# A change to a kernel

A Trainium2 kernel in Tile for eight cores. Each change is traced through the code before it is run; then its result is given, and at the end why.

## The inputs

From the reference program:

~~~python
kernel_name = 'mk_cond_seq_d2_seqx_r2_e56039'
~~~

The reference program's inputs, by name, type and shape, before any split over the cores:

~~~text
x: bfloat16 [8, 1024, 512]
cond_1024: bfloat16 [8, 512]
L0_cond_Wqkv: bfloat16 [512, 1536]
L0_cond_bqkv: bfloat16 [1536]
L0_cond_Wproj: bfloat16 [512, 512]
L0_cond_bproj: bfloat16 [512]
L0_cond_W1: bfloat16 [512, 2048]
L0_cond_b1: bfloat16 [2048]
L0_cond_W2: bfloat16 [2048, 512]
L0_cond_b2: bfloat16 [512]
L0_cond_Wt: bfloat16 [512, 3072]
L0_cond_bt: bfloat16 [3072]
L0_cond_g1: bfloat16 [512]
L0_cond_be1: bfloat16 [512]
L0_cond_g2: bfloat16 [512]
L0_cond_be2: bfloat16 [512]
L1_cond_w_proj: bfloat16 [1024, 512]
L1_cond_b_proj: bfloat16 [1024]
L1_cond_rms_weight: bfloat16 [512]
~~~

## The kernel

This version passes the check below. Lines that stand in the diff are not repeated here, as marked.

~~~python
from collections import deque
import concourse.bass as bass
from concourse import mybir
from concourse.masks import make_identity
BF = mybir.dt.bfloat16
F32 = mybir.dt.float32
# ... lines 7 to 13 stand in the diff
def input_shard_spec():
    return {
        "x": (("core_a", "core_b", "hbm"), None, None),
        "cond_1024": (("core_a", "core_b", "hbm"), None),
    }
def kernel(tc, ins, outs):
    nc = tc.nc
    out = outs[0]
    g = lambda n: ins["L0_cond_" + n]
    l1 = lambda n: ins["L1_cond_" + n]
    x_d = ins["x"][0]
    c_d = ins["cond_1024"]
    PE, SC = mybir.EngineType.PE, mybir.EngineType.Activation
    from contextlib import ExitStack
    es = ExitStack()
    with es:
        P = es.enter_context(tc.sbuf_pool(name="const", bufs=1))
        pt_pool = es.enter_context(tc.sbuf_pool(name="pt", bufs=6))
        w2b = es.enter_context(tc.sbuf_pool(name="work2", bufs=2))
        w1b = es.enter_context(tc.sbuf_pool(name="work1", bufs=1))
        sm = es.enter_context(tc.sbuf_pool(name="small", bufs=4))
        U = es.enter_context(tc.sbuf_pool(name="union", bufs=1))
        KB = 1024
        O_WT, O_WQKV, O_HT, O_XB, O_XN, O_WPJ, O_WL = 0, 24 * KB, 36 * KB, 44 * KB, 52 * KB, 56 * KB, 60 * KB
        O_WQ = 68 * KB
        ps_s = es.enter_context(tc.psum_pool(name="ps_s", bufs=3))
        ps_o = es.enter_context(tc.psum_pool(name="ps_o", bufs=1))
# ... lines 41 to 78 stand in the diff
        for i, ap in enumerate(
# ... lines 80 to 91 stand in the diff
        nc.vector.tensor_copy(idf[:], idb[:])
        mhalf = P.tile([128, 8], F32, name="mhalf")
        nc.vector.memset(mhalf[:], -0.5)
        onesf = P.tile([128, 128], F32, name="onesf")
        nc.vector.memset(onesf[:], 1.0)
        vaug = P.tile([128, 8, 16, 33], BF, name="vaug")
        nc.vector.memset(vaug[:, :, :, 32:33], 1.0)
# ... lines 99 to 108 stand in the diff
            nc.vector.tensor_scalar(sc1[:], th[:], 0.5, 0.5, op0=ALU.mult, op1=ALU.add)
# ... lines 110 to 116 stand in the diff
                        nc.tensor.matmul(
                            ps[:, n : n + 1],
                            wt[:, k, j * 128 : (j + 1) * 128],
                            sc[:, k : k + 1],
                            start=(k == 0),
                            stop=(k == 3),
                        )
            def mod_coef(ps, j0, gn, bn, nm):
                sh = sm.tile([128, 4], F32, name="sh" + nm)
                nc.vector.tensor_tensor(sh[:], ps[:, 0:4], col("bt", j0, 4), op=ALU.add)
                s1 = sm.tile([128, 4], F32, name="s1" + nm)
                nc.vector.tensor_tensor(s1[:], ps[:, 4:8], col("bt", j0 + 4, 4), op=ALU.add)
                nc.vector.tensor_scalar(s1[:], s1[:], 1.0, None, op0=ALU.add)
                a = P.tile([128, 4], F32, name="a" + nm)
                nc.vector.tensor_tensor(a[:], s1[:], col(gn, 0, 4), op=ALU.mult)
                b = P.tile([128, 4], F32, name="b" + nm)
                nc.vector.tensor_tensor(b[:], s1[:], col(bn, 0, 4), op=ALU.mult)
                nc.vector.tensor_tensor(b[:], b[:], sh[:], op=ALU.add)
# ... lines 135 to 141 stand in the diff
                for i, s in enumerate(srcs):
                    st = sm.tile([128, 6], F32, name="st", tag="st")
                    nc.vector.bn_stats(st[:], s)
                    nc.vector.bn_aggr(mv[:, i, :], st[:])
                ve = sm.tile([128, 4], F32, name="ve" + nm, tag="ve")
                nc.vector.tensor_scalar(ve[:, 0:n], mv[:, 0:n, 1], 1e-5, None, op0=ALU.add)
                rs = sm.tile([128, 4], F32, name="rs" + nm, tag="rs")
                nc.gpsimd.tensor_tensor(rs[:, 0:n], ve[:, 0:n], mhalf[:, 0:n], op=ALU.pow)
                return mv, rs
# ... lines 151 to 164 stand in the diff
                        k = kp * 2 + kk
                        pb = s[:, kk, :].bitcast(BF)
                        for i in range(4):
                            nc.tensor.transpose(
                                pb[:, i * 128 : (i + 1) * 128],
                                xn[:, i, k * 128 : (k + 1) * 128], idb[:],
                            )
                        dst = hT[:, k, G * 512 : (G + 1) * 512]
                        if kk == 0:
                            nc.vector.tensor_scalar(
                                dst, pb[:, 0:512], a1[:, k : k + 1], b1m[:, k : k + 1],
                                op0=ALU.mult, op1=ALU.add,
                            )
                        else:
                            nc.scalar.activation(
                                dst, pb[:, 0:512], ACT.Identity,
                                bias=b1m[:, k : k + 1], scale=a1[:, k : k + 1],
                            )
            def dps():
                return ps_d.tile([128, 512], F32, name="d", tag="d")
            def qk_proj(dst, ft, G, ps=None):
                ps = dps() if ps is None else ps
                for k in range(4):
                    nc.tensor.matmul(
                        ps, wqkv[:, k, ft * 128 : (ft + 1) * 128],
                        hT[:, k, G * 512 : (G + 1) * 512], start=(k == 0), stop=(k == 3),
                    )
                nc.vector.tensor_scalar(
                    dst[:, G * 512 : (G + 1) * 512], ps, col("bqkv", ft), None, op0=ALU.add
                )
            def v_proj(t, ps=None):
                ps = dps() if ps is None else ps
                for k in range(4):
                    nc.tensor.matmul(
                        ps, hT[:, k, t * 128 : (t + 1) * 128], wqkv[:, k, 1024:1536],
                        start=(k == 0), stop=(k == 3),
                    )
# ... lines 202 to 221 stand in the diff
                    for k in range(4):
                        nc.tensor.matmul(
                            ps[:], scb[:, k, :], wt[:, k, c0 : c0 + 512],
                            start=(k == 0), stop=(k == 3),
                        )
                    nc.vector.tensor_tensor(dst, ps[:], bcs[:, bi, :], op=ALU.add)
                return f
            bvb = P.tile([128, 4, 128], BF, name="bvb")
            def f_bv():
                nc.gpsimd.tensor_copy(
                    bvb[:], col("bqkv", 8, 4).unsqueeze(2).to_broadcast([128, 4, 128])
                )
                ps = dps()
                for k in range(4):
# ... lines 236 to 252 stand in the diff
                nc.vector.tensor_reduce(
                    am[:], cb, axis=AX.X, op=ALU.max, apply_absolute_value=True
                )
                nc.vector.tensor_scalar(am[:], am[:], EPS_Q, None, op0=ALU.max)
                ivs = P.tile([128, 1], F32, name="ivs")
                nc.vector.tensor_scalar(ivs[:], am[:], 1.0 / 127.0, None, op0=ALU.mult)
                scl = P.tile([128, 1], F32, name="scl")
                nc.vector.reciprocal(scl[:], am[:])
# ... lines 261 to 279 stand in the diff
                )
# ... lines 281 to 321 stand in the diff
            def run_fill(p, budget):
# ... lines 323 to 373 stand in the diff
                    for k in range(4):
                        nc.tensor.matmul(
                            ps[:], onT[:, k, qs * 128 : (qs + 1) * 128], wps[:, k, :],
# ... lines 377 to 409 stand in the diff
                            gT[:, hh * 8 : hh * 8 + 8, 0:Q], h1[:, hh * 8 : hh * 8 + 8, 0:Q], ACT.Gelu
                        )
                def f_w2(qs, part):
                    if part == 0:
                        st["ps"] = dps()
                    ps = st["ps"]
                    for k in range(part * 4, part * 4 + 4):
                        nc.tensor.matmul(
                            ps[:], gT[:, k, qs * 128 : (qs + 1) * 128], w2s[:, k, :],
                            start=(k == 0), stop=(k == 15),
                        )
                    if part == 3:
                        tk = t0 + qs
                        x2 = U.tile([128, 512], F32, name=f"x2_{tk}", offset=O_WL + (tk % 2) * 2 * KB)
                        nc.vector.tensor_tensor(x2[:], ps[:], x1b[:, qs, :], op=ALU.add)
                        jk = w2b.tile([128, 512], BF, name="jk", tag="jk")
                        ms = sm.tile([128, 1], F32, name="ms", tag="ms")
                        nc.vector.scalar_tensor_tensor(
                            jk[:], x2[:], 1.0 / 512.0, x2[:], op0=ALU.mult, op1=ALU.mult,
                            accum_out=ms[:],
                        )
                        nc.vector.tensor_scalar(ms[:], ms[:], 1e-6, None, op0=ALU.add)
                        inv = sm.tile([128, 1], F32, name="inv", tag="inv")
                        nc.gpsimd.tensor_tensor(inv[:], ms[:], mhalf[:, 0:1], op=ALU.pow)
                        y = U.tile([128, 512], F32, name=f"y_{tk}", offset=O_WL + 4 * KB + (tk % 2) * 2 * KB)
                        nc.vector.scalar_tensor_tensor(
                            y[:], x2[:], inv[:], wrow, op0=ALU.mult, op1=ALU.mult
                        )
                        yo = U.tile([128, 512], BF, name=f"yo_{tk}", offset=O_WQ + (tk % 2) * KB)
                        nc.vector.tensor_tensor(yo[:], y[:], srow, op=ALU.add)
                        every = U.tile([128, 8, 512], BF, name=f"every_{tk}", offset=O_WT + (tk % 3) * 8 * KB)
                        with tc.collective(
                            replica_groups=[list(range(8))], shared_outs=[every[:]], sems=1
                        ) as cc:
                            (recv,) = cc.sems
                            inc = cc.remote_dma_broadcast_einops(
                                every[:], yo[:], remote_sem=recv, repeat="R p f -> S p R f"
                            )
                            cc.wait_inc(recv, inc, acquire=[every[:]])
# ... lines 449 to 463 stand in the diff
            periods = []
            for ci, (q0, Q) in enumerate(CHUNKS):
                kpb = max(1, 512 // Q)
                for j in range(4):
                    for kb in range(8 // kpb):
                        periods.append((ci, j, kb, kpb))
            on_tiles = {}
            o_ps = {}
            SCALE = 32.0**-0.5
            def emit_qk(p):
                ci, j, kb, kpb = periods[p]
                q0, Q = CHUNKS[ci]
                res = []
                for pr in range(2):
                    s = stile()
                    for hh in range(2):
                        h = pr * 2 + hh
                        for i in range(kpb):
                            kt = kb * kpb + i
                            nc.tensor.matmul(
                                s[:, hh, i * Q : (i + 1) * Q],
                                kT[j][32 * h : 32 * h + 32, kt * 128 : (kt + 1) * 128],
                                qT[j][32 * h : 32 * h + 32, q0 : q0 + Q],
                                start=True, stop=True,
                            )
                    res.append(s)
                return res
            def emit_exp(p, ss):
                ci, j, kb, kpb = periods[p]
                q0, Q = CHUNKS[ci]
                W = Q * kpb
                res = []
                for s in ss:
                    pt = pt_pool.tile([128, 2, 512], BF, name="pt", tag="pt")
                    nc.scalar.activation(pt[:, :, 0:W], s[:, :, 0:W], ACT.Exp, scale=SCALE)
                    res.append(pt)
                return res
            def emit_av(p, pts):
                ci, j, kb, kpb = periods[p]
# ... lines 503 to 509 stand in the diff
                    for qs in range(nq):
                        for h in range(4):
                            nc.tensor.matmul(
                                o[:, qs, h, :],
                                pts[h // 2][:, h % 2, i * Q + qs * 128 : i * Q + (qs + 1) * 128],
                                vaug[:, kt, 4 * j + h, :],
                                start=(kt == 0 and qs == 0 and h == 0), stop=(kt == 7),
                                skip_group_check=True,
# ... lines 518 to 526 stand in the diff
                        o[:, 0:nq, :, 0:32],
                        rec[:, 0:nq, :].unsqueeze(3).to_broadcast([128, nq, 4, 32]),
                        op=ALU.mult,
                    )
                    if j == 3:
                        mlp_chunk(ci, p + 1, ci == len(CHUNKS) - 1)
            NP = len(periods)
            ss = emit_qk(0)
            prev = None
            for p in range(NP):
                run_fill(p, 0.0)
                nss = emit_qk(p + 1) if p + 1 < NP else None
                pts = emit_exp(p, ss)
# ... lines 540 to 545 stand in the diff
~~~

## The check

Each version is built for the chip and then run in the instruction-level simulator with its race detector on. The run must end, and the outputs must be finite and agree with the reference within bounds. A version can fail by a data race, a semaphore race, a deadlock, NaN or inf, wrong values, a read of memory that it has not written, or a refusal by the build. The simulator fills memory that was never written with NaN and refuses most reads of bytes that still belong to an earlier tile. Tile gives a tile its slot at its first write; tiles of one tag take their slots in the order in which the code first writes them, while other ready work may be reordered; a deadlock over slots is found when the kernel is built.

## Change 1, to the kernel above

~~~diff
--- before.py
+++ after.py
@@ -7,7 +7,7 @@
 ALU = mybir.AluOpType
 ACT = mybir.ActivationFunctionType
 AX = mybir.AxisListType
-CHUNKS = [(0, 384), (384, 256), (640, 256), (896, 128)]
+CHUNKS = [(0, 256), (256, 256), (512, 256), (768, 128), (896, 128)]
 MAGIC = 12582912.0
 EPS_Q = 1e-5
 FILL_NS = 930.0
@@ -41,38 +41,39 @@
         ps_d = es.enter_context(tc.psum_pool(name="ps_d", bufs=1))
         def stile():
             return ps_s.tile([128, 2, 512], F32, name="s", tag="s")
-        rows = P.tile([80, 128], BF, name="rows")
+        rows = P.tile([48, 128], BF, name="rows")
+        rows2 = P.tile([40, 128], BF, name="rows2")
         R = {}
-        off = 0
-        def ld_rows(name, ap, n, eng):
-            nonlocal off
-            eng.dma_start(out=rows[off : off + n, :], in_=ap.rearrange("(a p) -> a p", p=128))
-            R[name] = off
-            off += n
+        def ld_rows(tile_, base, name, ap, off, n):
+            nc.sync.dma_start(
+                out=tile_[off : off + n, :], in_=ap.rearrange("(a p) -> a p", p=128)
+            )
+            R[name] = base + off
         xb = U.tile([128, 8, 512], BF, name="xb", offset=O_XB)
         x_t = x_d.rearrange("(t p) f -> p t f", p=128)
         wt = U.tile([128, 4, 3072], BF, name="wt", offset=O_WT)
         wt_t = g("Wt").rearrange("(k p) n -> p k n", p=128)
         wqkv = U.tile([128, 4, 1536], BF, name="wqkv", offset=O_WQKV)
         wqkv_t = g("Wqkv").rearrange("(k p) n -> p k n", p=128)
-        ld_rows("c", c_d[0], 4, nc.sync)
-        nc.sync.dma_start(out=xb[:, 0:4, :], in_=x_t[:, 0:4, :])
-        ld_rows("bt", g("bt"), 24, nc.scalar)
-        nc.scalar.dma_start(out=wt[:, :, 0:1024], in_=wt_t[:, :, 0:1024])
-        ld_rows("g1", g("g1"), 4, nc.gpsimd)
-        ld_rows("be1", g("be1"), 4, nc.gpsimd)
-        ld_rows("bqkv", g("bqkv"), 12, nc.gpsimd)
-        ld_rows("g2", g("g2"), 4, nc.gpsimd)
-        ld_rows("be2", g("be2"), 4, nc.gpsimd)
-        ld_rows("b1", g("b1"), 16, nc.gpsimd)
-        ld_rows("bp1", l1("b_proj"), 8, nc.gpsimd)
-        NR = off
+        nc.sync.dma_start(out=xb[:, 0:2, :], in_=x_t[:, 0:2, :])
+        ld_rows(rows, 0, "c", c_d[0], 0, 4)
+        nc.sync.dma_start(out=xb[:, 2:4, :], in_=x_t[:, 2:4, :])
+        nc.sync.dma_start(out=wt[:, :, 0:1024], in_=wt_t[:, :, 0:1024])
+        ld_rows(rows, 0, "bt", g("bt"), 4, 24)
+        ld_rows(rows, 0, "g1", g("g1"), 28, 4)
+        ld_rows(rows, 0, "be1", g("be1"), 32, 4)
+        ld_rows(rows, 0, "bqkv", g("bqkv"), 36, 12)
         nc.sync.dma_start(out=wqkv[:, :, 0:1024], in_=wqkv_t[:, :, 0:1024])
-        nc.sync.dma_start(out=xb[:, 4:8, :], in_=x_t[:, 4:8, :])
+        nc.sync.dma_start(out=xb[:, 4:6, :], in_=x_t[:, 4:6, :])
+        nc.sync.dma_start(out=xb[:, 6:8, :], in_=x_t[:, 6:8, :])
         nc.sync.dma_start(out=wqkv[:, :, 1024:1536], in_=wqkv_t[:, :, 1024:1536])
-        rmsw = P.tile([4, 128], BF, name="rmsw")
-        nc.sync.dma_start(out=rmsw[:], in_=l1("rms_weight").rearrange("(a p) -> a p", p=128))
-        nc.sync.dma_start(out=wt[:, :, 1024:3072], in_=wt_t[:, :, 1024:3072])
+        ld_rows(rows2, 48, "g2", g("g2"), 0, 4)
+        ld_rows(rows2, 48, "be2", g("be2"), 4, 4)
+        ld_rows(rows2, 48, "b1", g("b1"), 8, 16)
+        ld_rows(rows2, 48, "bp1", l1("b_proj"), 24, 8)
+        ld_rows(rows2, 48, "rmsw", l1("rms_weight"), 32, 4)
+        nc.sync.dma_start(out=wt[:, :, 1024:2048], in_=wt_t[:, :, 1024:2048])
+        nc.sync.dma_start(out=wt[:, :, 2048:3072], in_=wt_t[:, :, 2048:3072])
         wpj = U.tile([128, 4, 512], BF, name="wpj", offset=O_WPJ)
         nc.sync.dma_start(out=wpj[:], in_=g("Wproj").rearrange("(k p) n -> p k n", p=128))
         bcs = P.tile([128, 5, 512], BF, name="bcs")
@@ -80,12 +81,12 @@
             [g("bt")[1024:1536], g("bt")[2560:3072], g("bproj"), g("b2"), c_d[0]]
         ):
             nc.sync.dma_start(out=bcs[:, i, :], in_=ap[0:512].partition_broadcast(128))
+        wl = U.tile([128, 8, 512], BF, name="wl", offset=O_WL)
+        nc.sync.dma_start(out=wl[:], in_=l1("w_proj").rearrange("(a p) n -> p a n", p=128))
         w1 = P.tile([128, 4, 2048], BF, name="w1")
         nc.sync.dma_start(out=w1[:], in_=g("W1").rearrange("(k p) n -> p k n", p=128))
         w2 = P.tile([128, 16, 512], BF, name="w2")
         nc.sync.dma_start(out=w2[:], in_=g("W2").rearrange("(k p) n -> p k n", p=128))
-        wl = U.tile([128, 8, 512], BF, name="wl", offset=O_WL)
-        nc.sync.dma_start(out=wl[:], in_=l1("w_proj").rearrange("(a p) n -> p a n", p=128))
         idb = P.tile([128, 128], BF, name="idb")
         make_identity(nc, idb[:])
         idf = P.tile([128, 128], F32, name="idf")
@@ -99,10 +100,13 @@
         with tc.manual_schedule(engines={PE, SC}):
             tps = stile()
             rps = tps[:, 0, :].bitcast(BF)
-            nc.tensor.transpose(rps[:, 0:NR], rows[0:NR, :], idb[0:NR, 0:NR])
-            cols = P.tile([128, 80], F32, name="cols")
-            nc.vector.tensor_copy(cols[:, 0:NR], rps[:, 0:NR])
-            col = lambda n, i=0, m=1: cols[:, R[n] + i : R[n] + i + m]
+            nc.tensor.transpose(rps[:, 0:48], rows[:, :], idb[0:48, 0:48])
+            cols = P.tile([128, 48], F32, name="cols")
+            cols2 = P.tile([128, 36], F32, name="cols2")
+            nc.vector.tensor_copy(cols[:], rps[:, 0:48])
+            def col(n, i=0, m=1):
+                r = R[n] + i
+                return cols[:, r : r + m] if r < 48 else cols2[:, r - 48 : r - 48 + m]
             th = sm.tile([128, 4], F32, name="th")
             nc.scalar.activation(th[:], col("c", 0, 4), ACT.Tanh, scale=0.5)
             sc1 = sm.tile([128, 4], F32, name="sc1")
@@ -110,7 +114,7 @@
             sc = P.tile([128, 4], BF, name="sc")
             nc.vector.tensor_tensor(sc[:], sc1[:], col("c", 0, 4), op=ALU.mult)
             scb = P.tile([128, 4, 128], BF, name="scb")
-            nc.vector.tensor_copy(scb[:], sc[:].unsqueeze(2).to_broadcast([128, 4, 128]))
+            nc.gpsimd.tensor_copy(scb[:], sc[:].unsqueeze(2).to_broadcast([128, 4, 128]))
             def tp_cols(ps, js):
                 for n, j in enumerate(js):
                     for k in range(4):
@@ -135,7 +139,6 @@
                 return a, b
             tp1 = stile()[:, 0, :]
             tp_cols(tp1, range(0, 8))
-            a1, b1m = mod_coef(tp1, 0, "g1", "be1", "m1")
             def ln_stats(srcs, nm):
                 n = len(srcs)
                 mv = sm.tile([128, 4, 2], F32, name="mv" + nm, tag="mv")
@@ -151,14 +154,20 @@
             hT = U.tile([128, 4, 1024], BF, name="hT", offset=O_HT)
             qT = [P.tile([128, 1024], BF, name=f"qT{j}") for j in range(4)]
             kT = [P.tile([128, 1024], BF, name=f"kT{j}") for j in range(4)]
-            def ln1_group(G):
-                mv, rs = ln_stats([xb[:, 4 * G + i, :] for i in range(4)], f"g{G}")
-                xn = U.tile([128, 4, 512], BF, name=f"xn{G}", offset=O_XN)
-                for i in range(4):
+            xns = {}
+            def ln1_norm(G, pr):
+                if pr == 0:
+                    xns[G] = U.tile([128, 4, 512], BF, name=f"xn{G}", offset=O_XN)
+                xn = xns[G]
+                ts = [4 * G + 2 * pr, 4 * G + 2 * pr + 1]
+                mv, rs = ln_stats([xb[:, t, :] for t in ts], f"g{G}{pr}")
+                for i, t in enumerate(ts):
                     nc.vector.tensor_scalar(
-                        xn[:, i, :], xb[:, 4 * G + i, :], mv[:, i, 0:1], rs[:, i : i + 1],
+                        xn[:, 2 * pr + i, :], xb[:, t, :], mv[:, i, 0:1], rs[:, i : i + 1],
                         op0=ALU.subtract, op1=ALU.mult,
                     )
+            def ln1_tr(G):
+                xn = xns[G]
                 for kp in range(2):
                     s = stile()
                     for kk in range(2):
@@ -202,20 +211,56 @@
                 nc.vector.tensor_copy(
                     vaug[:, t, :, 0:32], ps.rearrange("p (h d) -> p h d", d=32)
                 )
-            ln1_group(0)
+            ln1_norm(0, 0)
+            ln1_norm(0, 1)
+            a1, b1m = mod_coef(tp1, 0, "g1", "be1", "m1")
+            ln1_tr(0)
             s = stile()
             qk_proj(kT[0], 4, 0, s[:, 0, :])
             qk_proj(qT[0], 0, 0, s[:, 1, :])
-            ln1_group(1)
+            ln1_norm(1, 0)
+            ln1_norm(1, 1)
+            for t in range(0, 4, 2):
+                s = stile()
+                v_proj(t, s[:, 0, :])
+                v_proj(t + 1, s[:, 1, :])
+            ln1_tr(1)
+            qk_proj(kT[0], 4, 1)
             xr = P.tile([128, 8, 512], F32, name="xr")
-            rw = P.tile([128, 4, 512], F32, name="rw")
-            gate1, gate2, wrow, srow = (rw[:, i, :] for i in range(4))
-            r1 = P.tile([128, 2, 512], F32, name="r1")
+            rw = P.tile([128, 2, 512], F32, name="rw")
+            wrow, srow = (rw[:, i, :] for i in range(2))
+            gb = P.tile([128, 2, 512], BF, name="gb")
+            gate1, gate2 = (gb[:, i, :] for i in range(2))
+            r1 = P.tile([128, 2, 512], BF, name="r1")
+            wps = P.tile([128, 4, 512], BF, name="wps")
+            b1c = P.tile([128, 16], F32, name="b1c")
+            w2s = w2
             a2b = {}
+            def f_rows2():
+                ps = dps()
+                pb = ps[:].bitcast(BF)
+                nc.tensor.transpose(pb[:, 0:36], rows2[0:36, :], idb[0:36, 0:36])
+                nc.vector.tensor_copy(cols2[:], pb[:, 0:36])
             def f_mod2():
                 ps = dps()
                 tp_cols(ps, range(12, 20))
-                a2b["a"], a2b["b"] = mod_coef(ps, 12, "g2", "be2", "m2")
+                a2, b2 = mod_coef(ps, 12, "g2", "be2", "m2")
+                b2b = P.tile([128, 4], BF, name="b2b")
+                nc.vector.tensor_copy(b2b[:], b2[:])
+                a2b["a2"], a2b["b2b"] = a2, b2b
+            def f_w1bias():
+                ps = dps()
+                for f in range(16):
+                    for k in range(4):
+                        nc.tensor.matmul(
+                            ps[:, f : f + 1], w1[:, k, f * 128 : (f + 1) * 128],
+                            a2b["b2b"][:, k : k + 1], start=(k == 0), stop=(k == 3),
+                        )
+                nc.vector.tensor_tensor(b1c[:], ps[:, 0:16], col("b1", 0, 16), op=ALU.add)
+                for k in range(4):
+                    nc.vector.tensor_scalar(
+                        w1[:, k, :], w1[:, k, :], a2b["a2"][:, k : k + 1], None, op0=ALU.mult
+                    )
             def f_gate(dst, c0, bi):
                 def f():
                     ps = dps()
@@ -236,17 +281,21 @@
                     nc.tensor.matmul(
                         ps[:], bvb[:, k, :], wpj[:, k, :], start=(k == 0), stop=(k == 3)
                     )
-                nc.vector.tensor_tensor(r1[:, 0, :], ps[:], bcs[:, 2, :], op=ALU.add)
-                nc.gpsimd.tensor_tensor(r1[:, 0, :], r1[:, 0, :], gate1, op=ALU.mult)
-                for t in range(8):
-                    nc.gpsimd.tensor_tensor(xr[:, t, :], xb[:, t, :], r1[:, 0, :], op=ALU.add)
+                rt = w2b.tile([128, 512], BF, name="rt", tag="wq2")
+                nc.vector.tensor_tensor(rt[:], ps[:], bcs[:, 2, :], op=ALU.add)
+                nc.gpsimd.tensor_tensor(r1[:, 0, :], rt[:], gate1, op=ALU.mult)
+                for t in range(2):
+                    f_xr(t)
                 for k in range(4):
                     nc.gpsimd.tensor_tensor(wps[:, k, :], wpj[:, k, :], gate1, op=ALU.mult)
                 nc.gpsimd.tensor_tensor(r1[:, 1, :], bcs[:, 3, :], gate2, op=ALU.mult)
-                for k in range(16):
+                for t in range(2, 8):
+                    f_xr(t)
+            def f_xr(t):
+                nc.gpsimd.tensor_tensor(xr[:, t, :], xb[:, t, :], r1[:, 0, :], op=ALU.add)
+            def f_w2s(k0):
+                for k in range(k0, k0 + 4):
                     nc.gpsimd.tensor_tensor(w2s[:, k, :], w2[:, k, :], gate2, op=ALU.mult)
-            wps = P.tile([128, 4, 512], BF, name="wps")
-            w2s = w2
             def f_l1_a():
                 cb = bcs[:, 4, :]
                 am = sm.tile([128, 1], F32, name="am")
@@ -261,19 +310,22 @@
                 nc.vector.tensor_scalar(scl[:], scl[:], 127.0, None, op0=ALU.mult)
                 cq = P.tile([128, 512], F32, name="cq")
                 nc.gpsimd.tensor_scalar(cq[:], cb, scl[:], MAGIC, op0=ALU.mult, op1=ALU.add)
-                nc.gpsimd.tensor_scalar(
+                nc.vector.tensor_scalar(
                     cq[:], cq[:], MAGIC + 127.0, MAGIC - 128.0, op0=ALU.min, op1=ALU.max
                 )
                 nc.gpsimd.tensor_scalar(cq[:], cq[:], -MAGIC, ivs[:], op0=ALU.add, op1=ALU.mult)
-                rsum = P.tile([128, 1], F32, name="rsum")
+                rsum = P.tile([128, 8], F32, name="rsum")
+                a2b["cq"], a2b["rsum"] = cq, rsum
+            def f_l1_s(a):
                 nc.vector.tensor_reduce(
-                    rsum[:], wl[:].rearrange("p a n -> p (a n)"), axis=AX.X, op=ALU.add,
+                    a2b["rsum"][:, a : a + 1], wl[:, a, :], axis=AX.X, op=ALU.add,
                     apply_absolute_value=True,
                 )
-                a2b["cq"], a2b["rsum"] = cq, rsum
             def f_l1_b():
+                rs1 = sm.tile([128, 1], F32, name="rs1")
+                nc.vector.tensor_reduce(rs1[:], a2b["rsum"][:], axis=AX.X, op=ALU.add)
                 ps = dps()
-                nc.tensor.matmul(ps[:, 0:1], onesf[:], a2b["rsum"][:], start=True, stop=True)
+                nc.tensor.matmul(ps[:, 0:1], onesf[:], rs1[:], start=True, stop=True)
                 mean = P.tile([128, 1], F32, name="mean")
                 nc.vector.tensor_scalar(
                     mean[:], ps[:, 0:1], 1.0 / (1024 * 512), EPS_Q, op0=ALU.mult, op1=ALU.max
@@ -281,41 +333,40 @@
                 wsc = P.tile([128, 1], F32, name="wsc")
                 nc.vector.reciprocal(wsc[:], mean[:])
                 emb = P.tile([128, 8], F32, name="emb")
-                for a in range(8):
-                    t1 = U.tile([128, 512], F32, name=f"wq1_{a}", offset=O_WQ + (a % 2) * 2 * KB)
-                    nc.gpsimd.tensor_scalar(
-                        t1[:], wl[:, a, :], wsc[:], MAGIC, op0=ALU.mult, op1=ALU.add
-                    )
-                    nc.gpsimd.tensor_scalar(
-                        t1[:], t1[:], MAGIC + 1.0, MAGIC - 1.0, op0=ALU.min, op1=ALU.max
-                    )
-                    t2 = w2b.tile([128, 512], BF, name="wq2", tag="wq2")
-                    nc.gpsimd.tensor_scalar(t2[:], t1[:], -MAGIC, 1.0, op0=ALU.add, op1=ALU.mult)
-                    t3 = w2b.tile([128, 512], BF, name="wq3", tag="wq3")
-                    nc.vector.scalar_tensor_tensor(
-                        t3[:], t2[:], mean[:], a2b["cq"][:], op0=ALU.mult, op1=ALU.mult,
-                        accum_out=emb[:, a : a + 1],
-                    )
-                nc.vector.tensor_tensor(emb[:], emb[:], col("bp1", 0, 8), op=ALU.add)
-                a2b["emb"] = emb
+                a2b["emb"], a2b["mean"], a2b["wsc"] = emb, mean, wsc
+            def f_l1_q(a):
+                t1 = U.tile([128, 512], F32, name=f"wq1_{a}", offset=O_WQ + (a % 2) * 2 * KB)
+                nc.gpsimd.tensor_scalar(
+                    t1[:], wl[:, a, :], a2b["wsc"][:], MAGIC, op0=ALU.mult, op1=ALU.add
+                )
+                nc.vector.tensor_scalar(
+                    t1[:], t1[:], MAGIC + 1.0, MAGIC - 1.0, op0=ALU.min, op1=ALU.max
+                )
+                t2 = w2b.tile([128, 512], BF, name="wq2", tag="wq2")
+                nc.gpsimd.tensor_scalar(t2[:], t1[:], -MAGIC, 1.0, op0=ALU.add, op1=ALU.mult)
+                t3 = w2b.tile([128, 512], BF, name="wq3", tag="wq3")
+                nc.vector.scalar_tensor_tensor(
+                    t3[:], t2[:], a2b["mean"][:], a2b["cq"][:], op0=ALU.mult, op1=ALU.mult,
+                    accum_out=a2b["emb"][:, a : a + 1],
+                )
             def f_l1_c():
                 emb = a2b["emb"]
-                ps = dps()
-                pb = ps[:].bitcast(BF)
-                nc.tensor.transpose(pb[:, 0:4], rmsw[:], idb[0:4, 0:4])
+                nc.vector.tensor_tensor(emb[:], emb[:], col("bp1", 0, 8), op=ALU.add)
                 wc = P.tile([128, 4], F32, name="wc")
                 nc.vector.tensor_scalar(wc[:], emb[:, 0:4], 1.0, None, op0=ALU.add)
-                nc.vector.tensor_tensor(wc[:], wc[:], pb[:, 0:4], op=ALU.mult)
-                for which, src in ((0, wc[:, 0:4]), (1, emb[:, 4:8])):
-                    cbt = w1b.tile([128, 4, 128], F32, name="cbt", tag="cbt")
-                    nc.vector.tensor_copy(cbt[:], src.unsqueeze(2).to_broadcast([128, 4, 128]))
-                    ps = dps()
-                    for k in range(4):
-                        nc.tensor.matmul(
-                            ps[:, k * 128 : (k + 1) * 128], cbt[:, k, :], idf[:],
-                            start=True, stop=True,
-                        )
-                    nc.vector.tensor_copy(wrow if which == 0 else srow, ps[:])
+                nc.vector.tensor_tensor(wc[:], wc[:], col("rmsw", 0, 4), op=ALU.mult)
+                a2b["wc"] = wc
+            def f_l1_d(which):
+                src = a2b["wc"][:, 0:4] if which == 0 else a2b["emb"][:, 4:8]
+                cbt = w1b.tile([128, 4, 128], F32, name="cbt", tag="cbt")
+                nc.gpsimd.tensor_copy(cbt[:], src.unsqueeze(2).to_broadcast([128, 4, 128]))
+                ps = dps()
+                for k in range(4):
+                    nc.tensor.matmul(
+                        ps[:, k * 128 : (k + 1) * 128], cbt[:, k, :], idf[:],
+                        start=True, stop=True,
+                    )
+                nc.vector.tensor_copy(wrow if which == 0 else srow, ps[:])
             fill = deque()
             def add(cost, fn, deadline=10**9, earliest=0):
                 fill.append((cost, fn, deadline, earliest))
@@ -323,51 +374,63 @@
                 while fill:
                     cost, fn, dl, ea = fill[0]
                     must = any(f[2] <= p for f in fill)
-                    if not must and (budget <= 0 or ea > p):
+                    if not must and (budget < 0.5 * cost or ea > p):
                         break
                     fill.popleft()
-                    fn()
+                    budget += fn() or 0.0
                     budget -= cost
-            D1 = 860.0
-            add(D1, lambda: qk_proj(kT[0], 4, 1), 2)
-            for t in range(8):
-                add(D1, lambda t=t: v_proj(t), t + 1)
+            D1 = 880.0
+            for t in range(4, 8):
+                add(D1, lambda t=t: v_proj(t), 3)
             for j in range(1, 4):
-                add(D1, lambda j=j: qk_proj(kT[j], 4 + j, 0), 8 * j - 2)
-                add(D1, lambda j=j: qk_proj(qT[j], j, 0), 8 * j - 2)
-                add(D1, lambda j=j: qk_proj(kT[j], 4 + j, 1), 8 * j + 2)
+                add(D1, lambda j=j: qk_proj(kT[j], 4 + j, 0), 4 * j - 2)
+                add(D1, lambda j=j: qk_proj(qT[j], j, 0), 4 * j - 2)
+                add(D1, lambda j=j: qk_proj(kT[j], 4 + j, 1), 4 * j)
+            add(100.0, f_rows2)
             add(800.0, f_mod2)
             add(D1, f_gate(gate1, 1024, 0))
             add(D1, f_gate(gate2, 2560, 1))
             add(D1, f_bv)
             for j in range(4):
-                add(D1, lambda j=j: qk_proj(qT[j], j, 1), 30)
-            add(0.0, f_l1_a)
-            add(200.0, f_l1_b)
-            add(1500.0, f_l1_c, 10**9, 44)
+                add(D1, lambda j=j: qk_proj(qT[j], j, 1), 15)
+            late = []
+            late.append((1600.0, f_w1bias))
+            for k0 in range(0, 16, 4):
+                late.append((0.0, lambda k0=k0: f_w2s(k0)))
+            late.append((0.0, f_l1_a))
+            for a in range(8):
+                late.append((0.0, lambda a=a: f_l1_s(a)))
+            late.append((200.0, f_l1_b))
+            for a in range(8):
+                late.append((0.0, lambda a=a: f_l1_q(a)))
+            late.append((0.0, f_l1_c))
+            late.append((500.0, lambda: f_l1_d(0)))
+            late.append((500.0, lambda: f_l1_d(1)))
+            late = deque(late)
             def mlp_chunk(ci, p0, last):
                 q0, Q = CHUNKS[ci]
                 nq = Q // 128
                 on = on_tiles[ci]
                 t0 = q0 // 128
                 st = {}
-                x1 = U.tile([128, 3, 512], F32, name=f"x1_{ci}", offset=O_HT)
-                x1b = U.tile([128, 3, 512], F32, name=f"x1b_{ci}", offset=O_XB + (ci % 2) * 6 * KB)
-                onT = U.tile([128, 4, 384], BF, name=f"onT_{ci}", offset=O_WPJ)
-                xn2 = w1b.tile([128, 3, 512], BF, name="xn2", tag="xn2")
-                h2T = w1b.tile([128, 4, 384], BF, name="h2T", tag="h2T")
-                h1 = U.tile([128, 16, 384], BF, name=f"h1_{ci}", offset=O_WQKV)
+                x1 = U.tile([128, 2, 512], F32, name=f"x1_{ci}", offset=O_HT)
+                x1b = U.tile([128, 2, 512], F32, name=f"x1b_{ci}", offset=O_XB + (ci % 2) * 6 * KB)
+                onT = U.tile([128, 4, 256], BF, name=f"onT_{ci}", offset=O_WPJ)
+                xn2 = w1b.tile([128, 2, 512], BF, name="xn2", tag="xn2")
+                h2T = w1b.tile([128, 4, 256], BF, name="h2T", tag="h2T")
+                h1 = U.tile([128, 16, 256], BF, name=f"h1_{ci}", offset=O_WQKV)
                 gT = h1
-                def f_ot(qs):
+                def f_ot():
                     ps = dps()
                     pb = ps[:].bitcast(BF)
                     for k in range(4):
-                        nc.tensor.transpose(
-                            pb[:, k * 128 : (k + 1) * 128], on[:, qs, k * 128 : (k + 1) * 128], idb[:]
-                        )
+                        for qs in range(nq):
+                            nc.tensor.transpose(
+                                pb[:, k * Q + qs * 128 : k * Q + (qs + 1) * 128],
+                                on[:, qs, k * 128 : (k + 1) * 128], idb[:],
+                            )
                     nc.vector.tensor_copy(
-                        onT[:, :, qs * 128 : (qs + 1) * 128],
-                        pb[:, 0:512].rearrange("p (k q) -> p k q", k=4),
+                        onT[:, :, 0:Q], pb[:, 0 : 4 * Q].rearrange("p (k q) -> p k q", k=4)
                     )
                 def f_proj(qs):
                     ps = dps()
@@ -377,33 +440,50 @@
                             start=(k == 0), stop=(k == 3),
                         )
                     nc.vector.tensor_tensor(x1[:, qs, :], ps[:], xr[:, t0 + qs, :], op=ALU.add)
+                    mv, rs = ln_stats([x1[:, qs, :]], f"c{ci}{qs}")
                     nc.gpsimd.tensor_tensor(x1b[:, qs, :], x1[:, qs, :], r1[:, 1, :], op=ALU.add)
-                    if qs == nq - 1:
-                        mv, rs = ln_stats([x1[:, i, :] for i in range(nq)], f"c{ci}")
-                        for i in range(nq):
-                            nc.vector.tensor_scalar(
-                                xn2[:, i, :], x1[:, i, :], mv[:, i, 0:1], rs[:, i : i + 1],
-                                op0=ALU.subtract, op1=ALU.mult,
-                            )
-                def f_h2(k):
+                    nc.vector.tensor_scalar(
+                        xn2[:, qs, :], x1[:, qs, :], mv[:, 0, 0:1], rs[:, 0:1],
+                        op0=ALU.subtract, op1=ALU.mult,
+                    )
+                def f_h2():
                     ps = dps()
                     pb = ps[:].bitcast(BF)
-                    for i in range(nq):
-                        nc.tensor.transpose(
-                            pb[:, i * 128 : (i + 1) * 128], xn2[:, i, k * 128 : (k + 1) * 128], idb[:]
-                        )
-                    nc.vector.tensor_scalar(
-                        h2T[:, k, 0:Q], pb[:, 0:Q], a2b["a"][:, k : k + 1], a2b["b"][:, k : k + 1],
-                        op0=ALU.mult, op1=ALU.add,
-                    )
-                def f_w1(f):
-                    ps = dps()
                     for k in range(4):
-                        nc.tensor.matmul(
-                            ps[:, 0:Q], w1[:, k, f * 128 : (f + 1) * 128], h2T[:, k, 0:Q],
-                            start=(k == 0), stop=(k == 3),
-                        )
-                    nc.vector.tensor_scalar(h1[:, f, 0:Q], ps[:, 0:Q], col("b1", f), None, op0=ALU.add)
+                        for i in range(nq):
+                            nc.tensor.transpose(
+                                pb[:, k * Q + i * 128 : k * Q + (i + 1) * 128],
+                                xn2[:, i, k * 128 : (k + 1) * 128], idb[:],
+                            )
+                    nc.vector.tensor_copy(
+                        h2T[:, :, 0:Q], pb[:, 0 : 4 * Q].rearrange("p (k q) -> p k q", k=4)
+                    )
+                fpu = 512 // Q
+                def f_w1(u, ps=None):
+                    ps = dps()[:] if ps is None else ps
+                    for i in range(fpu):
+                        f = u * fpu + i
+                        for k in range(4):
+                            nc.tensor.matmul(
+                                ps[:, i * Q : (i + 1) * Q], w1[:, k, f * 128 : (f + 1) * 128],
+                                h2T[:, k, 0:Q], start=(k == 0), stop=(k == 3),
+                            )
+                    nc.vector.tensor_tensor(
+                        h1[:, u * fpu : (u + 1) * fpu, 0:Q],
+                        ps.rearrange("p (f q) -> p f q", q=Q),
+                        b1c[:, u * fpu : (u + 1) * fpu].unsqueeze(2).to_broadcast([128, fpu, Q]),
+                        op=ALU.add,
+                    )
+                nu = 16 // fpu
+                def f_burst():
+                    half = nu // 2
+                    s = None
+                    for n, u in enumerate(range(half, nu)):
+                        if n % 2 == 0:
+                            s = stile()
+                        f_w1(u, s[:, n % 2, :])
+                    f_gelu()
+                    return 0.0 if last else 5500.0
                 def f_gelu():
                     for hh in range(2):
                         nc.scalar.activation(
@@ -449,15 +529,13 @@
                         nc.sync.dma_start(
                             out=out[:, tk * 128 : tk * 128 + 128, :].rearrange("r p f -> p r f"), in_=every[:]
                         )
-                for qs in range(nq):
-                    add(250.0, lambda qs=qs: f_ot(qs), earliest=p0 + 1)
+                add(250.0 * nq, f_ot, earliest=p0 + 1)
                 for qs in range(nq):
                     add(D1, lambda qs=qs: f_proj(qs))
-                for k in range(4):
-                    add(60.0 * nq, lambda k=k: f_h2(k), earliest=p0 + 5)
-                for f in range(16):
-                    add(D1 * Q / 512, lambda f=f: f_w1(f))
-                add(0.0, f_gelu)
+                add(250.0 * nq, f_h2, earliest=p0 + 4 + nq)
+                for u in range(nu // 2):
+                    add(D1, lambda u=u: f_w1(u))
+                add(D1 * nu / 2, f_burst)
                 for qs in range(nq):
                     for part in range(4):
                         add(D1, lambda qs=qs, part=part: f_w2(qs, part))
@@ -503,7 +581,7 @@
                 q0, Q = CHUNKS[ci]
                 nq = Q // 128
                 if kb == 0:
-                    o_ps["t"] = ps_o.tile([128, 3, 4, 33], F32, name="o", tag="o")
+                    o_ps["t"] = ps_o.tile([128, 2, 4, 33], F32, name="o", tag="o")
                 o = o_ps["t"]
                 for i in range(kpb):
                     kt = kb * kpb + i
@@ -518,9 +596,9 @@
                             )
                 if kb == 8 // kpb - 1:
                     if j == 0:
-                        on_tiles[ci] = w2b.tile([128, 3, 512], BF, name="on", tag="on")
+                        on_tiles[ci] = P.tile([128, CHUNKS[ci][1] // 128, 512], BF, name=f"on_{ci}")
                     on = on_tiles[ci]
-                    rec = sm.tile([128, 3, 4], F32, name="rec", tag="rec")
+                    rec = sm.tile([128, 2, 4], F32, name="rec", tag="rec")
                     nc.vector.reciprocal(rec[:, 0:nq, :], o[:, 0:nq, :, 32])
                     nc.vector.tensor_tensor(
                         on[:, 0:nq, j * 128 : (j + 1) * 128].rearrange("p q (h d) -> p q h d", d=32),
@@ -540,6 +618,10 @@
                 if prev is not None:
                     emit_av(p - 1, prev)
                 run_fill(p, FILL_NS)
+                if p >= 14 and late:
+                    for _ in range(2):
+                        if late:
+                            late.popleft()[1]()
                 prev, ss = pts, nss
             emit_av(NP - 1, prev)
             run_fill(10**9, 1e18)
~~~

### Trace

**Step 1. Hunks in diff order.**
- `CHUNKS` becomes 256, 256, 256, 128, 128.
- `rows` [80] splits into `rows` [48] and `rows2` [40]. All loads go to `nc.sync`, `xb` and `wt` load in pieces, `rmsw` joins `rows2`, and `wl` loads earlier.
- `cols` splits into `cols` [48] and `cols2` [36], with `col()` choosing between them.
- `scb` is copied on gpsimd, and `mod_coef` "m1" moves later.
- `ln1_group` becomes `ln1_norm` plus `ln1_tr`. `v_proj` 0..3 and `kT[0]` G1 move ahead of the loop.
- `rw` shrinks, `gb` and `r1` are BF. `f_rows2`, `f_w1bias`, `f_xr`, `f_w2s`, `f_l1_s`, `f_l1_q` and `f_l1_d` are new.
- `run_fill` has a new budget rule, a `late` deque appears, and deadlines change.
- `mlp_chunk` tiles shrink; `f_ot`, `f_h2` and `f_w1` are merged; `f_burst` is new.
- `o` and `rec` shrink, `on` becomes P tiles `on_{ci}`, and `late` pops two per period from p=14.

**Step 2. Row tables.** `rows` is filled by c 0..4, bt 4..28, g1 28..32, be1 32..36 and bqkv 36..48, which is all 48 rows. The transpose reads all 48. `rows2` is filled at 0..36; rows 36..40 stay unwritten, but `rows2[0:36, :]` is all that is read. `col("b1",0,16)`: R is 56, so `cols2[:, 8:24]`. bp1 gives 24:32 and rmsw 32:36. `col("bqkv", 8, 4)` gives 44:48, inside `cols`. No slice straddles the split. `cols2` is written in `f_rows2`, so every later reader must be traced after it; Step 4 settles that.

**Step 3. Prologue.** Is `a1` available to `ln1_tr(0)`? `mod_coef` is called on the line before. `tp1` stays in its `s` slot meanwhile, and no `stile()` is called between. `xn1` takes the bytes of `xn0` in `ln1_norm(1, 0)`, and the readers of `xn0` in `ln1_tr(0)` are traced earlier, so the first write has a release to wait for that depends on nothing later. `v_proj(t, s[:, 0, :])` and `s[:, 1, :]` use two banks of one tile and need only G0 of `hT`, written by `ln1_tr(0)`. `kT[0]` G1 follows `ln1_tr(1)`.

**Step 4. Fill order by hand.** With 930 and D1=880, one unit leaves 50, below 440, so one unit per period.
- p0: v4. p1: v5. p2: deadline 2 forces v6, v7, kT1 G0, qT1 G0; then kT1 G1.
- p3 to p8: kT2, qT2, kT2 G1, kT3, qT3, kT3 G1.
- p9: `f_rows2` (100), then `f_mod2` (800 against 830 left).
- p10: gate1. p11: gate2. p12: `f_bv`. p13: qT0 G1. p14: qT1 G1. p15: forced qT2 and qT3 G1.

Readers: `emit_qk(4)` at p3 needs j=1, done at p2; `emit_qk(8)` at p7 and `emit_qk(12)` at p11 are served. `emit_av(2)` at p3 reads kt 4, 5 and `emit_av(3)` at p4 reads 6, 7; v4..v7 are done by p2. G1 of `qT` is first needed by `emit_qk(32)`. `f_bv` at p12 has both gates, and `f_xr` is defined by then.

**Step 5. The late deque.** There are 1+4+1+8+1+8+1+2 = 26 entries, two per period, so p=14..26. `f_w1bias` at p14 reads `a2b["b2b"]`, set at p9. It reads `w1` unscaled for the bias and then scales it in place, the order the algebra needs. Its 16 column groups share a bank, each finished before the next `start`; the Trainium skill's PSUM page says `first_mm` clears bits and not data, so finished columns survive.

**Step 6. Chunk 0 against late.** `mlp_chunk(0, 16)` is called at p16. p17: `f_ot` (500) leaves 430, below 440, so `f_proj` goes at p18 and p19. `f_h2` waits for 22. `f_w1` u=0..3 run at p23..26, after `b1c` at p14. Then `f_burst` costs 880*8/2 = 3520, and `budget < 0.5 * cost` is 930 < 1760, so it breaks. Its deadline is 10**9, so it stays at the head for the rest of the loop.

Does this blockage starve anything? Later chunks queue behind it, and `run_fill(10**9, 1e18)` makes every entry "must". All are emitted FIFO. The loop needs `o`, `s`, `pt` and `rec` slots, and no loop instruction reads a blocked result. The attention outputs wait in `on_0`..`on_4`, separate P tiles, so no rotation can block. That is slow, not wrong.

**Step 7. Could `dps` deadlock?** `ps_d` has one slot, and `f_w2` holds `st["ps"]` over four units. A late PE user between them would wait on a tile that ends later in PE order. `late` empties at p26, and the first `f_w2` comes after `f_burst`, in the flush. No intruder exists. `f_burst` uses `stile()`, whose slots are free after `emit_exp(63)`.

**Step 8. Union bytes.**
- `x2`, `y` lie over `wl` (60..68 KB); the last `wl` read is in `f_l1_q`, before the flush.
- `yo` lies over `wq1_a`; same answer.
- `x1` (36..40) lies over `hT`, last read at p15, written at p18.
- `h1` (8 KB at 24) lies over `wqkv`, dead after p15.
- `onT` lies over `wpj`, last read in `f_bv` at p12.
- `x1b` odd is 50..54 KB, over the end of `xb` and over `xn`; `f_xr` for all eight t is in `f_bv`.
- `every` lies over `wt`, last read by gate2.

Across chunks the FIFO puts `f_w2` of one chunk before the first write of the next chunk's `h1`, and tiles made early by `mlp_chunk` take a place only at first write.

**Step 9. Shapes and operands.** `f_ot` and `f_h2` fill 4*Q ≤ 1024 BF, exactly one bank. In `f_w1`, fpu*Q = 512; `h1` slice, `ps` and broadcast `b1c` are all [128, fpu, Q], with one PSUM input. For Q=128, nu=4: units 0, 1, then burst 2, 3. For Q=256: 0..3, then 4..7 over two `s` tiles. `f_gelu` follows all. `o` has 264 fp32, one bank. New gpsimd operands (`scb`, `cbt`, `rt`, `gb`) are all SBUF. `f_l1_s` reduces into F32.

**Step 10. Space and precision.** Per partition: `on` +8-6, `rw` -4, `gb` +2, `r1` -2, `xn2` and `h2T` -2 KB: a net fall. PSUM stays at 6+1+1 banks. `gb`, `r1` and the scaled `w1` are rounded to bf16, as weights and activations already were. The printed lines do not give the bounds.

**Step 11. Collective.** The `every` lines are unchanged, and tk still runs 0..7 in order, with t0 = 0, 2, 4, 6, 7. The `nc.sync.dma_start` after `cc.wait_inc` is untouched.

**Step 12. Weighing.** No fault was met. The riskiest new access is `f_w2` reading `wrow` and overwriting `wl` while `late` works on its own counter; 26 entries from p=14 end at p=26, before the first `f_w2`. What remains is rounding and the large flush. The forecast is a pass.

Verdict before the run: it passes the check (chance of passing: 80 in 100).

### Result

The version passed the check.

## Why change 1 passed

A near version deadlocked:

~~~text
concourse.bass_interp.DeadlockException: Deadlock detected!
Tile on_2477 (needed by I-2480, InstTensorTensor from kernel.py::603) is waiting for a slot of tag 'on' (without tag= or offset=, a tile's tag is its name) of pool 'work2' (bufs=2); all of that tag's slots are held by on_1362, on_2002.
Tile o_2503 (needed by I-2504, InstMatmult from kernel.py::590) is waiting for a slot of tag 'o' (without tag= or offset=, a tile's tag is its name) of pool 'ps_o' (bufs=1); all of that tag's slots are held by o_2422.
If the tiles on a line above must be live at the same time, raise bufs= for their tag or give some of them another tag.
[cut]
~~~

From that version to this one:

~~~diff
--- before.py
+++ after.py
@@ -597,5 +597,5 @@
                 if kb == 8 // kpb - 1:
                     if j == 0:
-                        on_tiles[ci] = w2b.tile([128, 2, 512], BF, name="on", tag="on")
+                        on_tiles[ci] = P.tile([128, CHUNKS[ci][1] // 128, 512], BF, name=f"on_{ci}")
                     on = on_tiles[ci]
                     rec = sm.tile([128, 2, 4], F32, name="rec", tag="rec")
~~~

The weakest place is the queue stalled behind `f_burst`. For a 256-wide chunk it costs 880 * 8 / 2 = 3520. A loop call brings at most 930, below half the cost (1760), so `budget < 0.5 * cost` breaks; its deadline is 10**9. From p27 it blocks the FIFO until the final flush, so `f_ot` for every chunk after the first is issued only after all loop matmuls. Until then their `on` tiles stay live.

This version gives each chunk its own tile, `P.tile(..., name=f"on_{ci}")`, so no normalisation waits for an `on` slot.

The near version kept two slots of tag `on`. The message has `on_2477` waiting while `on_1362` and `on_2002` hold both. By the code these are chunks 1 and 2, and the waiter is chunk 3: the `f_ot` of chunk 0 is issued at p17, ahead of the stall, and lets its tile go. The waiting multiply would let `o_2422` go, and `o_2503` needs its single slot. Later PE matmuls stand behind that one, including the `f_ot` transposes that would release `on`. The rule comes from the message and the code: tiles live together need that many slots.

The old kernel also had two `on` slots. There `budget <= 0` let any head unit run on a positive budget, so no cost could block the queue for good.

On a chip. No chip run of this version is shown, and a pass in the simulator leaves that open.

The trace in hindsight. The forecast was right. Step 6 decided it: it found the blocked head and closed it with the "separate P tiles", the line the near version lacks. Step 12 then named a different access as riskiest.

Step 4 is false at "p9: `f_rows2` (100), then `f_mod2` (800 against 830 left)". After `kT[3]` G1 at p8, 50 is left, and 50 < 0.5 * 100 is not true, so `f_rows2` runs at p8 and `f_mod2` has the full 930 at p9. The order of `cols2` is unharmed.

The pass settles step 10's doubt about bf16 rounding, in the simulator only.

To carry over. When a fill queue's rule changes so that a costly unit can stay at the head, count the tiles whose only readers wait behind it and compare that with the slots of their tag.
